# A change to a kernel

A Trainium2 kernel in raw Bass. Each change is traced through the code before it is run; then its result is given, and at the end why.

## The inputs

From the reference program:

~~~python
kernel_name = 'mk_gnn_resnorm_d4_gnn_r64_6b2bac'
~~~

The reference program's inputs, by name, type and shape:

~~~text
x: float32 [128, 768]
src: int32 [2048]
dst: int32 [2048]
edge_attr_32: float32 [2048, 32]
edge_type_3: int32 [2048]
node_type_6: int32 [128]
L0_gnn_W1: float32 [768, 6144]
L0_gnn_a_src1: float32 [8, 768]
L0_gnn_a_dst1: float32 [8, 768]
L0_gnn_b1: float32 [6144]
L0_gnn_W2: float32 [6144, 768]
L0_gnn_a_src2: float32 [1, 768]
L0_gnn_a_dst2: float32 [1, 768]
L0_gnn_b2: float32 [768]
L1_gnn_W_type: float32 [6, 768, 768]
L1_gnn_b_type: float32 [6, 768]
L1_gnn_msg_W1: float32 [1536, 768]
L1_gnn_msg_b1: float32 [768]
L1_gnn_msg_W2: float32 [768, 768]
L1_gnn_msg_b2: float32 [768]
L1_gnn_edge_W1: float32 [32, 192]
L1_gnn_edge_b1: float32 [192]
L1_gnn_edge_W2: float32 [192, 1]
L1_gnn_edge_b2: float32 [1]
L1_gnn_agg_W1: float32 [768, 768]
L1_gnn_agg_b1: float32 [768]
L1_gnn_agg_W2: float32 [768, 768]
L1_gnn_agg_b2: float32 [768]
L1_gnn_out_W: float32 [768, 768]
L1_gnn_out_b: float32 [768]
L1_gnn_ln_g: float32 [768]
L1_gnn_ln_b: float32 [768]
L2_gnn_W1: float32 [768, 2048]
L2_gnn_a1_src: float32 [4, 512]
L2_gnn_a1_dst: float32 [4, 512]
L2_gnn_b1: float32 [2048]
L2_gnn_W2: float32 [2048, 768]
L2_gnn_a2_src: float32 [1, 768]
L2_gnn_a2_dst: float32 [1, 768]
L2_gnn_b2: float32 [768]
L3_gnn_W1: float32 [3, 768, 768]
L3_gnn_q1: float32 [768, 4]
L3_gnn_k1: float32 [768, 4]
L3_gnn_b1: float32 [768]
L3_gnn_W2: float32 [3, 768, 768]
L3_gnn_q2: float32 [768, 1]
L3_gnn_k2: float32 [768, 1]
L3_gnn_b2: float32 [768]
~~~

## The kernel

This version passes the check below. Parts that the changes do not touch are left out, as marked.

~~~python
from contextlib import ExitStack
import concourse.bass as bass
from concourse import mybir
F32 = mybir.dt.float32
F32R = mybir.dt.float32r
BF16 = mybir.dt.bfloat16
F16 = mybir.dt.float16
I32 = mybir.dt.int32
U32 = mybir.dt.uint32
ALU = mybir.AluOpType
ACT = mybir.ActivationFunctionType
P = 128
D = 768
KT = D // P
HALF = D // 2
E = 2048
ET = E // P
EA = 32
H4 = D // 4
TYPES = 6
# ... lines 21 to 30 left out
RAW = 8
# ... lines 32 to 35 left out
CHUNK = 3 * D
NB = H0 * KT + H2 * (C2 // P) + 2 * KT
def build(nc, io, out):
    ctx = ExitStack()
    with ctx:
# ... lines 41 to 62 left out
        L1T = {}
# ... lines 64 to 96 left out
        X = sb("X", [P, D])
        xT = sb("xT", [P, D])
        lay = sb("lay", [P, 3, D])
        parts = sb("parts", [P, 8 * D + 3 * ET * P], F32R)
        G = sb("G", [P, 6, D])
        Hs = sb("Hs", [P, 2, D])
        tmp = sb("tmp", [P, 3, D])
        elT = sb("elT", [P, 3, D])
        bias = sb("bias", [P, 6, D])
        ident = sb("ident", [P, P])
# ... lines 107 to 117 left out
        idx = sb("idx", [P, 3, ET], I32)
        idf = sb("idf", [P, 2, ET])
        tyo = sb("tyo", [TYPES, P])
        sewr = sb("sewr", [1, P])
        ew = sb("ew", [P, ET])
        ewhl = sb("ewhl", [P, ET, 2], F32R)
# ... lines 124 to 130 left out
        qk = sb("qk", [P, KT, 8])
# ... lines 132 to 135 left out
        pq = parts[:, 0:4 * D].rearrange("p (a b) -> p a b", a=4)
        el = parts[:, 4 * D:8 * D].rearrange("p (a b) -> p a b", a=4)
        oh = parts[:, 8 * D:8 * D + 2 * ET * P].rearrange("p (t j n) -> p t j n", t=ET, j=2)
        ohe = parts[:, 8 * D + 2 * ET * P:8 * D + 3 * ET * P].rearrange("p (t n) -> p t n", t=ET)
        whi = parts[:, 0:2 * CHUNK].rearrange("p (s k c) -> p s k c", s=PARTS, k=3)
        wlo = parts[:, 2 * CHUNK:4 * CHUNK].rearrange("p (s k c) -> p s k c", s=PARTS, k=3)
        xhi = parts[:, 4 * CHUNK:4 * CHUNK + D]
        xlo = parts[:, 4 * CHUNK + D:4 * CHUNK + 2 * D]
        ohk = bias[:, 0:4, :].rearrange("p a b -> p (a b)").bitcast(BF16).rearrange("p (t n) -> p t n", t=ET)
        ohd = bias[:, 4:6, :].rearrange("p a b -> p (a b)")[:, 0:ET * P // 2].bitcast(BF16).rearrange("p (t n) -> p t n", t=ET)
        eW1 = bias[:, 5, D - 2 * H4:D - H4]
        eW2 = bias[:, 5, D - H4:D]
        ejunk = bias[:, 5, 0:H4]
        ea = lay[:, 0, 0:ET * EA].rearrange("p (t c) -> p t c", t=ET)
        hid = G[:, 0:4, :].rearrange("p a b -> p (a b)").rearrange("p (t c) -> p t c", t=ET)
        bst = Hs[0:NB, 1, 0:P]
        bty = Hs[0:TYPES, 1, :]
        b2row = elT[0:1, 0, :]
        rows = G[:, :, :].rearrange("p a b -> p (a b)").bitcast(I32)
        rowT = [rows[:, j * E:(j + 1) * E].rearrange("p (m t) -> p t m", t=ET) for j in range(2)]
        xm = [lay[:, j, :] for j in range(2)]
        hT = lay[:, 2, :]
        junk = tmp[:, 2, :]
        sc, wt, wtT = (att[:, j, :] for j in range(3))
        HP, AC, TP, SB = (ps(name) for name in ("HP", "AC", "TP", "SB"))
        def two(pair):
            return pair[:, :, 0:HALF]
        def ea_T(q):
            if q < 3:
                return lay[:, 1:3, :].rearrange("p a b -> p (a b)")[:, q * 512:(q + 1) * 512]
            return elT[:, 2, 0:512]
        def gather_pair(t):
# ... lines 168 to 173 stand in the diff
            return buf[:, h * HALF:(h + 1) * HALF]
        def block_of(pair, c):
# ... lines 176 to 181 stand in the diff
        def ev(name):
            if name not in made:
                made[name] = sem(name)
            return made[name]
        RN = REL * P
# ... lines 187 to 190 left out
        def weight3(v):
            return by_parity(tmp[:, 2, :], v)
        def weight3_T(v):
            return by_parity(Hs[:, 0, :], v)
        def bank3(v, j):
            return (SB, AC)[v % 2][:, j, 0:RN]
        G0, G0F, G2, G2F = 0, H0, H0 + 1, H0 + 1 + H2
        NG = G2F + 1
        FINALS = (G0F, G2F)
        def width(g):
            return C2 if G2 <= g < G2F else D
        def inner(g):
            return g if g <= G0F else g - 1
# ... lines 204 to 209 stand in the diff
        def hbuf(g):
            return Hs[:, g % 2, 0:width(g)]
        def dot_of(g, j):
            return alph[:, g % 2, j:j + 1]
        def hbank(g):
# ... lines 215 to 222 left out
        def w_of(n):
            k, c = shape_of(n)
            return raw[:, n % RAW, 0:k * c].rearrange("p (k c) -> p k c", k=k)
# ... lines 226 to 229 left out
        def half_of(k):
            n, h = SPLIT[k]
            return w_of(n)[:, :, h * HALF:(h + 1) * HALF]
        def chunk_part(n):
            return 0 if n in [L1D["out_W", 0]] + [L0W1[i, 0] for i in range(H0)] + [L3W[y, r, 0] for y in (1, 2) for r in range(REL)] else 1
        def first_halves(k):
            return sum(1 for n, h in SPLIT[:k + 1] if h == 0)
# ... lines 237 to 239 left out
        def bc(v):
            return v.partition_broadcast(P)
# ... lines 242 to 244 left out
        def _(sp):
            def chunk(n):
                if n < PIECED:
                    for j in range(3):
                        sp.dma_start(w_of(n)[:, j, :], chunks[n][:, j, :]).then_inc(raw_landed[n % RAW] if j == 2 else ev(f"piece{n}{j}"), 16)
                    return
                if n >= RAW:
                    sp.wait_ge(used, n - RAW + 1)
                sp.dma_start(w_of(n), chunks[n]).then_inc(raw_landed[n % RAW], 16)
            def load_bias(name):
                sp.dma_start(bias_of(name), bc(io[name])).then_inc(ev("ld_" + name), 16)
# ... lines 256 to 262 stand in the diff
                elif g == G0F:
                    a, b = io["L0_gnn_a_src2"][0], io["L0_gnn_a_dst2"][0]
                elif g < G2F:
                    a, b = io["L2_gnn_a1_src"][g - G2], io["L2_gnn_a1_dst"][g - G2]
# ... lines 267 to 274 stand in the diff
            for n in range(N):
                for g in range(4, G0F + 1):
                    if n == L0W1[g - 3, 1] + RAW + 2:
                        sp.wait_ge(ev("dots"), g - 2)
                        load_arow(g)
                if n == L0W1[5, 0]:
                    sp.wait_ge(ev("counted"), 1)
                    load_bias("L0_gnn_b2")
                if n == L1T[2, 0]:
                    sp.wait_ge(ev("summed"), H0)
                    sp.dma_start(bty, io["L1_gnn_b_type"]).then_inc(ev("ld_bty"), 16)
                if n == L1T[3, 1]:
                    sp.wait_ge(used, L0W2[6, 1] + 1)
                    sp.dma_start(b2row, io["L1_gnn_msg_b2"].rearrange("(a n) -> a n", a=1)).then_inc(ev("ld_b2row"), 16)
                if n == L1T[4, 0]:
                    sp.wait_ge(ev("dots"), G0F + 1)
                    sp.wait_ge(ev("ew_dot"), 1)
                    sp.dma_start(rows[:, 0:E], bc(io["src"])).then_inc(ev("ld_rows"), 16)
                    sp.dma_start(rows[:, E:2 * E], bc(io["dst"])).then_inc(ev("ld_rows"), 16)
                if n == L1T[4, 1]:
                    for name in ("L1_gnn_msg_b1", "L1_gnn_out_b", "L1_gnn_ln_g", "L1_gnn_ln_b"):
                        load_bias(name)
                if n == L1D["msg_W2", 0]:
                    sp.dma_start(qk[:, :, 0:H3], tiles(io["L3_gnn_q1"])).then_inc(ev("ld_qk"), 16)
                    sp.dma_start(qk[:, :, H3:2 * H3], tiles(io["L3_gnn_k1"])).then_inc(ev("ld_qk"), 16)
                if n == L2W1[0, 0]:
                    sp.wait_ge(ev("oh_made"), ET)
# ... lines 302 to 318 left out
                if n == 2:
                    sp.dma_start(bst[0:H0 * KT, :], rows_of("L0_gnn_b1")).then_inc(ev("ld_bst"), 16)
                    sp.dma_start(bst[H0 * KT:64, :], rows_of("L2_gnn_b1")).then_inc(ev("ld_bst"), 16)
                    sp.dma_start(bst[64:64 + KT, :], rows_of("L1_gnn_agg_b1")).then_inc(ev("ld_bst"), 16)
                    sp.dma_start(bst[64 + KT:64 + 2 * KT, :], rows_of("L1_gnn_agg_b2")).then_inc(ev("ld_bst"), 16)
                if n in (2, 3, 4):
                    load_arow(n - 1)
                if n == 20:
                    sp.dma_start(lay[:, 0, 0:ET * EA], io["edge_attr_32"].rearrange("(p t) c -> p (t c)", t=ET)).then_inc(ev("ld_edge"), 16)
                    sp.wait_ge(ev("edge_zeros"), 1)
                    sp.dma_start(eW1[0:EA, :], io["L1_gnn_edge_W1"]).then_inc(ev("ld_edge"), 16)
                    sp.dma_start(eW1[EA:EA + 1, :], io["L1_gnn_edge_b1"].rearrange("(a n) -> a n", a=1)).then_inc(ev("ld_edge"), 16)
                    sp.dma_start(eW2, bc(io["L1_gnn_edge_W2"].rearrange("n a -> (n a)"))).then_inc(ev("ld_edge"), 16)
                    sp.dma_start(eb2[:, :], bc(io["L1_gnn_edge_b2"])).then_inc(ev("ld_edge"), 16)
                    sp.dma_start(tyb[:, :], bc(io["node_type_6"])).then_inc(ev("ld_tyb"), 16)
            sp.wait_ge(ev("dots"), NG)
            sp.dma_start(G[:, 4, :], bc(io["L3_gnn_q2"].rearrange("d a -> (d a)"))).then_inc(ev("ld_qk2"), 16)
            sp.dma_start(G[:, 5, :], bc(io["L3_gnn_k2"].rearrange("d a -> (d a)"))).then_inc(ev("ld_qk2"), 16)
# ... lines 337 to 341 left out
        def _(pe):
            def wait_chunk(n):
                pe.wait_ge(raw_landed[n % RAW], 16 * (n // RAW + 1))
            def dense(outs, left, n, kts, start, stop, mid=None, halves_out=None):
                k, c = shape_of(n)
                w = w_of(n)
                if n < PIECED:
# ... lines 349 to 355 left out
                    last.then_inc(used, 1)
# ... lines 357 to 365 left out
                last.then_inc(used, 1)
            def split_half(o, n, h, start, stop):
# ... lines 368 to 370 left out
                for j in range(3):
                    kt = 3 * a + j
# ... lines 373 to 378 left out
                else:
                    last.then_inc(used, 1)
# ... lines 381 to 428 left out
            def turn(g):
# ... lines 430 to 434 left out
                pe.transpose(SB[:, 1, 0:P], wt, ident[:, :]).then_inc(ev("turned"), 1)
# ... lines 436 to 470 left out
            def count_edges():
                pe.wait_ge(ev("onehots"), ET)
# ... lines 473 to 484 left out
            def edge_hidden(n):
                if n < 2:
                    pe.wait_ge(ev("ea_out"), ET // 4 - 1 + n)
# ... lines 488 to 501 left out
            pe.transpose(SB[:, 1, 0:NB], bst, ident[0:NB, 0:NB]).then_inc(ev("bst"), 1)
# ... lines 503 to 537 left out
            edge_hidden(2)
            edge_hidden(3)
            turn(G0F)
            edge_hidden(4)
            gat_sum(G0F)
            edge_hidden(5)
# ... lines 544 to 570 stand in the diff
                    xt_ready(1, 0)
                    for s in range(ET):
                        last = pe.matmul(TP[:, 0, 0:2], ohe[:, s, :], ewhl[:, s, :], start=s == 0, stop=s == ET - 1)
                    last.then_inc(ev("sew_sum"), 1)
                if t == 4:
                    pe.wait_ge(ev("sew"), 1)
                    pe.matmul(TP[0:1, 0, 0:P], sew[:, :], ident[:, :], start=True, stop=True).then_inc(ev("sew_row"), 1)
            def left_h(kt):
                return hT[:, kt * P:(kt + 1) * P]
# ... lines 580 to 585 stand in the diff
            def gather(t):
                pe.wait_ge(ev("oh_made"), t + 1)
                if t >= 3:
                    pe.wait_ge(ev("relu_out"), t - 2)
                if t == 0:
                    pe.wait_ge(ev("sew_row_out"), 1)
# ... lines 592 to 595 left out
                for h in range(2):
# ... lines 597 to 599 left out
                    for m in range(4):
                        last = pe.matmul(gather_pair(t)[:, h, 0:HALF], oh[:, t, m // 2, :], half(pq[:, m, :], h),
                                         start=m == 0, stop=m == 3)
                last.then_inc(ev("gathered"), 1)
            def scatter(s):
                pe.wait_ge(ev("r_hi"), s + 1)
                pe.wait_ge(ev("r_lo"), s + 1)
                for h in range(2):
                    for m in range(2):
                        last = pe.matmul(AC[:, h, 0:HALF], ohe[:, s, :], half(el[:, 2 * (s % 2) + m, :], h),
                                         start=s == 0 and m == 0, stop=s == ET - 1 and m == 1)
                last.then_inc(ev("scattered"), 1)
            for t in range(ET + 2):
                if t < ET:
                    gather(t)
                if t == ET + 1:
                    pe.wait_ge(ev("ld_b2row"), 16)
                    pe.wait_ge(ev("relu_out"), ET - 1)
                    for c in range(KT):
                        pe.matmul(block_of(SB, c), b2row[:, c * P:(c + 1) * P], sewr[:, :], start=c % 3 == 0, stop=False,
                                  skip_group_check=True)
                if t >= 2:
                    scatter(t - 2)
            def product_T(j, pair, n0, right):
                for c in range(KT):
                    for kt in range(KT):
                        n = n0 + kt // 3
                        if c == 0:
                            if kt % 3 == 0:
                                wait_chunk(n)
                            if j == 1 and kt % 3 == 0:
                                pe.wait_ge(ev("chain0"), kt // 3 + 1)
                            if j == 2:
                                pe.wait_ge(ev("chain1"), kt + 1)
                        last = pe.matmul(block_of(pair, c), w_of(n)[:, kt % 3, c * P:(c + 1) * P], right[:, kt * P:(kt + 1) * P],
                                         start=kt == 0, stop=kt == KT - 1)
                        if c == KT - 1 and kt == 2:
                            last.then_inc(used, 1)
                    if c == 2:
                        last.then_inc(ev(f"product{j}"), 1)
                last.then_inc(used, 1)
            transposes(2, tmp[:, 0, :])
            n0 = L1D["msg_W2", 0]
            for a in range(2):
# ... lines 644 to 651 left out
                last.then_inc(used, 1)
# ... lines 653 to 784 left out
            def sum2(r0, r1, pair, h, n):
                pe.wait_ge(ev("turned2_out"), n)
                for r in range(r0, r1):
                    last = pe.matmul(pair[:, h, 0:HALF], weight3_T(H3)[:, r * P:(r + 1) * P], half(G[:, r, :], h),
# ... lines 789 to 793 left out
            spread2(0, 2, AC[:, 0, :], 2)
            xt_ready(4, 1)
            dense(halves(HP), left_x, L3W[2, 2, 1], range(3, 6), False, True, None, "xr_half")
            turn2(0, 2, AC[:, 1, :], 1)
            keep_busy(2, SB[:, 1, :])
            sum2(0, 2, TP, 0, 1)
            spread2(2, 3, SB[:, 0, :], 3)
            sum2(0, 2, TP, 1, 1)
            keep_busy(5, SB[:, 1, :])
            turn2(2, 3, SB[:, 1, :], 2)
            keep_busy(2, AC[:, 1, :])
# ... lines 805 to 808 left out
        def _(act):
            def xt_half(k, h, dest=xT):
                act.wait_ge(ev("ts_out"), 2 * k + h + 1)
                act.activation(half(dest, h), TP[:, h, 0:HALF], ACT.Copy).then_inc(ev(f"xt{h}"), 1)
            def hi(n, h):
                k = SPLIT.index((n, h))
                act.wait_ge(raw_landed[n % RAW], 16 * (n // RAW + 1))
                if k >= PARTS:
                    if SPLIT[k - PARTS][1] == 0:
                        act.wait_ge(ev("first_half"), first_halves(k - PARTS))
                    else:
                        act.wait_ge(used, SPLIT[k - PARTS][0] + 1)
                act.activation(hi_of(k), half_of(k), ACT.Copy).then_inc(ev("hi_made"), 1)
            def x_hi(k):
                for h in range(2):
                    act.wait_ge(ev("ts_out"), 2 * k + h + 1)
                    act.activation(half(xhi, h), TP[:, h, 0:HALF], ACT.Copy).then_inc(ev("x_hi"), 1)
# ... lines 826 to 828 left out
            def turned_out(g):
# ... lines 830 to 835 left out
                act.activation(wtT, SB[:, 1, 0:P], ACT.Copy).then_inc(ev("turned_out"), 1)
            def norm_half(k, last=False, summed=False):
                act.wait_ge(ev("shift"), k)
                src = HP[:, 1, 0:HALF] if summed else half(X[:, :], 1)
                act.activation(half(X[:, :], 1), src, ACT.Identity, bias=mv[:, 4:5], scale=mv[:, 3:4])\
                   .then_inc(ev("normed1" if last else "ts_src1"), 1)
            def h_out(g, n):
                act.wait_ge(used, n + 1)
# ... lines 844 to 850 stand in the diff
                o, i = (cols(hbuf(g)), two(HP)) if width(g) == D else (hbuf(g), hbank(g))
                act.activation(o, i, ACT.Copy).then_inc(ev("h_out"), 1)
            def final_out(g, n):
                f = 0 if g == G0F else 1
                act.wait_ge(ev("summed"), inner(g - 1) + 1)
                for h in range(2):
                    if h == 0:
                        act.wait_ge(ev("h2_half"), f + 1)
                    else:
                        act.wait_ge(used, n + 1)
                    act.activation(half(hbuf(g), h), AC[:, h, 0:HALF], ACT.Copy).then_inc(ev("final_out"), 1)
            def elu_exp(g):
                act.wait_ge(ev("zmin"), inner(g) + 1)
                c = width(g)
                act.activation(tmp[:, 1, 0:c], tmp[:, 1, 0:c], ACT.Exp).then_inc(ev("elu_exp"), 1)
            def ea_out(q):
                act.wait_ge(ev("ea_T"), q + 1)
                act.activation(ea_T(q)[0:EA, :], TP[0:EA, q % 2, :], ACT.Copy).then_inc(ev("ea_out"), 1)
# ... lines 869 to 878 left out
            for j, name in enumerate(("dst", "src", "edge_type_3")):
                act.dma_start(idx[:, j, :], io[name].rearrange("(p t) -> p t", t=ET)).then_inc(ev("ld_idx"), 16)
# ... lines 881 to 886 left out
            act.activation(xhi, xT[:, :], ACT.Copy).then_inc(ev("x_hi"), 1)
            h_out(0, L0W1[0, 1])
            act.wait_ge(ev("bst"), 1)
            act.activation(biasT[:, :], SB[:, 1, 0:NB], ACT.Copy).then_inc(ev("biasT"), 1)
# ... lines 891 to 913 left out
            for q in range(4):
                if q == 3:
                    act.wait_ge(used, L0W2[5, 1] + 1)
# ... lines 917 to 929 left out
            act.wait_ge(ev("xm"), 2)
            for h in range(2):
                xt_half(1, h)
            for n in range(6, 8):
                hid_out(n)
# ... lines 935 to 946 stand in the diff
                act.wait_ge(ev("q_sum"), h + 1)
                act.activation(half(pq[:, 2, :], h), half(tmp[:, 2, :], h), ACT.Copy).then_inc(ev("pq_hi"), 1)
            for t in range(ET):
                act.wait_ge(ev("gathered"), t + 1)
                if t >= 2:
                    act.wait_ge(ev("r_lo"), t - 1)
                act.activation(cols(tmp[:, t % 2, :]), two(gather_pair(t)), ACT.Relu, scale=ew[:, t:t + 1])\
# ... lines 954 to 957 left out
                act.activation(el[:, 2 * (t % 2), :], tmp[:, t % 2, :], ACT.Copy).then_inc(ev("r_hi"), 1)
            act.wait_ge(ev("scattered"), ET)
            act.wait_ge(ev("r_lo"), ET)
            act.activation(half(tmp[:, 0, :], 0), AC[:, 0, 0:HALF], ACT.Copy).then_inc(ev("ts_src0"), 1)
            xt_half(2, 0, xm[0])
# ... lines 963 to 965 left out
            for h in range(2):
                if h == 0:
                    act.wait_ge(ev("product0"), 1)
                else:
                    act.wait_ge(used, L1D["msg_W2", 1] + 1)
                act.activation(half(xm[1], h), SB[:, h, 0:HALF], ACT.Copy).then_inc(ev("chain0"), 1)
            for h in range(2):
                if h == 0:
                    act.wait_ge(ev("product1"), 1)
                else:
                    act.wait_ge(used, L1D["agg_W1", 1] + 1)
                for c in range(3 * h, 3 * h + 3):
                    act.activation(xm[0][:, c * P:(c + 1) * P], block_of(HP, c), ACT.Relu, bias=biasT[:, 64 + c:65 + c])\
                       .then_inc(ev("chain1"), 1)
            for h in range(2):
                act.wait_ge(ev("joined"), h + 1)
                act.activation(half(xhi, h), half(xm[1], h), ACT.Copy).then_inc(ev("x_hi"), 1)
# ... lines 983 to 1005 left out
            def xrT_out(r):
# ... lines 1007 to 1009 left out
                act.activation(cols(G[:, 3, :]), two(TP), ACT.Copy).then_inc(ev("xrT_out"), 1)
# ... lines 1011 to 1015 left out
            def turned3_out(v):
# ... lines 1017 to 1019 left out
                act.activation(weight3_T(v), bank3(v, 1), ACT.Copy).then_inc(ev("turned3_out"), 1)
# ... lines 1021 to 1024 left out
            for r in range(REL - 1):
                act.wait_ge(used, L3W[1, r, 1] + 1)
                if r == 0:
                    act.wait_ge(ev("dots"), NG)
                act.activation(cols(G[:, r, :]), two((HP, SB)[r]), ACT.Copy).then_inc(ev("xr_out"), 1)
# ... lines 1030 to 1036 left out
            for h in range(2):
                if h == 0:
                    act.wait_ge(ev("first_half"), first_halves(SPLIT.index((L3W[1, 2, 1], 0))))
                else:
                    act.wait_ge(used, L3W[1, 2, 1] + 1)
                act.activation(half(G[:, 2, :], h), HP[:, h, 0:HALF], ACT.Copy).then_inc(ev("xr_out"), 1)
                if h == 0:
                    xrT_out(1)
            for h in range(2):
# ... lines 1046 to 1048 left out
                act.activation(half(G[:, 3, :], h), TP[:, h, 0:HALF], ACT.Copy).then_inc(ev("xrT_out"), 1)
# ... lines 1050 to 1058 left out
            for h in range(2):
                act.wait_ge(ev("zmin3"), h + 1)
                act.activation(half(tmp[:, 1, :], h), half(tmp[:, 1, :], h), ACT.Exp).then_inc(ev("elu_exp3"), 1)
            x_hi(5)
            for h in range(2):
                act.wait_ge(ev("x_lo"), 4 + h)
                act.activation(half(xT[:, :], h), TP[:, h, 0:HALF], ACT.Copy).then_inc(ev(f"xt{h}"), 1)
# ... lines 1066 to 1068 left out
            for r in range(REL):
                if r < REL - 1:
                    act.wait_ge(used, L3W[2, r, 1] + 1)
                    act.activation(cols(G[:, r, :]), two((HP, SB)[r % 2]), ACT.Copy).then_inc(ev("xr_out"), 1)
                    continue
# ... lines 1074 to 1076 left out
                for h in range(2):
                    if h == 0:
                        act.wait_ge(ev("xr_half"), 1)
                    else:
                        act.wait_ge(used, L3W[2, r, 1] + 1)
                    act.activation(half(G[:, r, :], h), (HP, SB)[r % 2][:, h, 0:HALF], ACT.Copy).then_inc(ev("xr_out"), 1)
            act.wait_ge(ev("turned2"), 1)
            act.activation(weight3_T(H3)[:, 0:2 * P], AC[:, 1, 0:2 * P], ACT.Copy).then_inc(ev("turned2_out"), 1)
# ... lines 1085 to 1089 left out
            act.activation(weight3_T(H3)[:, 2 * P:RN], SB[:, 1, 0:P], ACT.Copy).then_inc(ev("turned2_out"), 1)
            norm_half(4, last=True)
        @block.vector
        def _(dve):
# ... lines 1094 to 1100 left out
            def lo(n, h):
                k = SPLIT.index((n, h))
                dve.wait_ge(ev("hi_made"), k + 1)
                dve.tensor_tensor(lo_of(k), half_of(k), hi_of(k).bitcast(F32), ALU.subtract).then_inc(ev("lo_made"), 1)
            def x_lo(k):
                for h in range(2):
                    dve.wait_ge(ev("x_hi"), 2 * k - 5 + h + 1)
                    dve.tensor_tensor(half(xlo, h), TP[:, h, 0:HALF], half(xhi, h).bitcast(F32), ALU.subtract).then_inc(ev("x_lo"), 1)
            def dots(g):
# ... lines 1110 to 1116 stand in the diff
                        dve.wait_ge(ev("final_out"), (2 if g == G2F else 0) + h + 1)
                        for j in range(2):
                            ins = dve.tensor_tensor_reduce(half(junk, h), half(hbuf(g), h), half(arow(g)[j], h), 1.0, 0.0,
                                                           ALU.mult, ALU.add, dot_of(g, 2 * h + j))
                            if h == 1 and j == 0:
# ... lines 1122 to 1127 left out
                for j in range(2):
                    ins = dve.tensor_tensor_reduce(junk[:, 0:c], hbuf(g), arow(g)[j], 1.0, 0.0, ALU.mult, ALU.add,
                                                   dot_of(g, j))
                    done(ins, ("asrc", "dots")[j])
            def scores(g):
                dve.wait_ge(ev("spread"), g + 1)
                done(dve.tensor_scalar(sc, SB[:, 0, 0:P], -1.0, dot_of(g, 1), ALU.mult, ALU.subtract), "scored")
# ... lines 1135 to 1144 left out
            def elu_in(g):
# ... lines 1146 to 1149 left out
                for b in range(2):
                    k0, k1 = 3 * b, min(3 * b + 3, c // P)
                    first = (g * KT if g < G0F else H0 * KT + (g - G2) * (C2 // P)) + k0
                    m = k1 - k0
                    ins = dve.tensor_tensor(three(tmp[:, 0, k0 * P:k1 * P]), three(TP[:, b, 0:m * P]),
# ... lines 1155 to 1159 left out
                done(dve.tensor_scalar(tmp[:, 1, 0:c], tmp[:, 0, 0:c], 0.0, None, ALU.min), "zmin")
            def elu_end(g):
                dve.wait_ge(ev("elu_exp"), inner(g) + 1)
                if inner(g) >= 3:
                    prior = L0W2[g - 3, 1] if g < G0F else (L0W2[inner(g) - 3, 1] if inner(g) - 3 < H0 else L2W2[0, 1])
                    dve.wait_ge(used, prior + 1)
                c = width(g)
                done(dve.scalar_tensor_tensor(elbuf(g), tmp[:, 1, 0:c], -1.0, tmp[:, 0, 0:c], ALU.add, ALU.max), "elu")
            def stats_half(h, src, bank=None):
                dve.bn_stats(st[:, h, :], half(src, h) if bank is None else bank).then_inc(ev("vector_step"), 1)
# ... lines 1170 to 1177 left out
            def norm_x(k, last=False, summed=False):
                stats_end(k)
                done(dve.scalar_tensor_tensor(mv[:, 4:5], mv[:, 0:1], -1.0, mv[:, 3:4], ALU.mult, ALU.mult), "shift")
                src = HP[:, 0, 0:HALF] if summed else half(X[:, :], 0)
# ... lines 1182 to 1187 left out
            def xt_half(k, dest=xT):
                dve.wait_ge(ev("ts_out"), 2 * k + 2)
                dve.tensor_copy(half(dest, 1), TP[:, 1, 0:HALF]).then_inc(ev("xt1"), 1)
# ... lines 1191 to 1206 left out
            def edge_logits():
                dve.wait_ge(ev("hid_out"), ET // 2)
# ... lines 1209 to 1250 left out
            dve.tensor_tensor(xlo, xT[:, :], xhi.bitcast(F32), ALU.subtract).then_inc(ev("x_lo"), 1)
# ... lines 1252 to 1287 left out
            done(dve.tensor_scalar(tyo[:, :], tyb[0:TYPES, :], iotap[0:TYPES, 0:1], None, ALU.is_equal), "tyo")
# ... lines 1289 to 1293 left out
            def masked(t, h):
                if t == 0:
                    dve.wait_ge(ev("ts_out"), 2 + h + 1)
                    x = TP[:, h, 0:HALF]
                else:
                    x = half(xT[:, :], h)
                dve.scalar_tensor_tensor(three(half(xm[t % 2], h)), tyb[:, :].unsqueeze(1).broadcast_to((P, 3, P)), float(t),
                                         three(x), ALU.is_equal, ALU.mult).then_inc(ev("xm"), 1)
            def edge_onehots(t):
                for j in range(2):
                    ins = dve.tensor_scalar(oh[:, t:t + 4, j, :], rowT[j][:, t:t + 4, :], iotap[:, 0:1], None, ALU.is_equal)
                ins.then_inc(ev("oh_made"), 4)
# ... lines 1306 to 1312 left out
            for t in range(ET):
                dve.tensor_scalar(ohe[:, t, :], iota[:, 0:P], idf[:, 0, t:t + 1], None, ALU.is_equal).then_inc(ev("ohe_made"), 1)
            edge_weights()
            dve.wait_ge(ev("ew_hi"), 1)
            dve.tensor_tensor(ewhl[:, :, 1], ew[:, :], ewhl[:, :, 0].bitcast(F32), ALU.subtract).then_inc(ev("ew_split"), 1)
            for t in range(2, TYPES):
# ... lines 1319 to 1337 stand in the diff
                    dve.wait_ge(ev("q_half"), 1)
                else:
                    dve.wait_ge(used, L1M[3] + 1)
                done(dve.tensor_tensor(half(tmp[:, 2, :], h), SB[:, h, 0:HALF], half(bias_of("L1_gnn_msg_b1"), h), ALU.add), "q_sum")
            for h in range(2):
                dve.wait_ge(ev("pq_hi"), 2 + h)
                dve.tensor_tensor(half(pq[:, 3, :], h), half(tmp[:, 2, :], h), half(pq[:, 2, :], h).bitcast(F32), ALU.subtract)\
                   .then_inc(ev("pq_lo"), 1)
            for h in range(2):
                step(dve.tensor_tensor(three(half(hT, h)), three(half(hT, h)),
                                       biasT[:, 70 + 3 * h:73 + 3 * h].unsqueeze(2).broadcast_to((P, 3, P)), ALU.add))
            for t in range(ET):
# ... lines 1350 to 1352 left out
                dve.tensor_tensor(el[:, 2 * (t % 2) + 1, :], tmp[:, t % 2, :], el[:, 2 * (t % 2), :].bitcast(F32), ALU.subtract)\
                   .then_inc(ev("r_lo"), 1)
            dve.wait_ge(ev("scattered"), ET)
            done(dve.tensor_copy(half(tmp[:, 0, :], 1), AC[:, 1, 0:HALF]), "ts_src1")
            xt_half(2, xm[0])
# ... lines 1358 to 1361 left out
            for h in range(2):
                if h == 0:
                    dve.wait_ge(ev("product2"), 1)
                else:
                    dve.wait_ge(used, L1D["agg_W2", 1] + 1)
                done(dve.tensor_tensor(half(xm[1], h), TP[:, h, 0:HALF], half(hT, h), ALU.add), "joined")
                dve.wait_ge(ev("x_hi"), 1 + h + 1)
                dve.tensor_tensor(half(xlo, h), half(xm[1], h), half(xhi, h).bitcast(F32), ALU.subtract).then_inc(ev("chain2"), 1)
            y = tmp[:, 0, :]
            for h in range(2):
                if h == 0:
                    dve.wait_ge(ev("first_half"), first_halves(SPLIT.index((L1D["out_W", 1], 0))))
                else:
                    dve.wait_ge(used, L1D["out_W", 1] + 1)
                step(dve.tensor_tensor(half(y, h), AC[:, h, 0:HALF], half(bias_of("L1_gnn_out_b"), h), ALU.add))
                stats_half(h, y)
            dve.wait_ge(ev("ld_L1_gnn_ln_g"), 16)
            stats_end(1, lambda: step(dve.scalar_tensor_tensor(y, y, mv[:, 0:1], bias_of("L1_gnn_ln_g"), ALU.subtract, ALU.mult)))
# ... lines 1380 to 1460 left out
            def scores2(n, r0, r1, bank, low):
                dve.wait_ge(ev("spread2"), n)
                s = score3(H3)[:, r0 * P:r1 * P]
                step(dve.scalar_tensor_tensor(s.rearrange("p (r n) -> p r n", n=P), bank[:, 0:(r1 - r0) * P].rearrange("p (r n) -> p r n", n=P),
                                              -1.0, qkn[:, 8, r0:r1].unsqueeze(2).broadcast_to((P, r1 - r0, P)), ALU.mult, ALU.subtract))
# ... lines 1466 to 1472 left out
            done(scores2(1, 0, 2, AC[:, 0, :], low), "lowest2")
# ... lines 1474 to 1489 left out
            for h in range(2):
                dve.wait_ge(ev("early_sum"), h + 1)
                step(dve.scalar_tensor_tensor(half(X[:, :], h), TP[:, h, 0:HALF], early_scale, half(X[:, :], h), ALU.mult, ALU.add))
# ... lines 1493 to 1495 left out
        def _(pool):
# ... lines 1497 to 1499 left out
            pool.memset(ident[:, :], 0.0).then_inc(ev("pool_step"), 1)
# ... lines 1501 to 1503 left out
            pool.memset(neghalf[:, :], -0.5).then_inc(ev("consts"), 1)
            pool.wait_ge(ev("pool_step"), 1)
            pool.affine_select(out=ident[:, :], in_=ident[:, :], compare_op=ALU.not_equal, fill=1.0, base=0,
                               pattern=[[-1, P]], channel_multiplier=1).then_inc(ev("consts"), 1)
            pool.memset(eW1, 0.0).then_inc(ev("edge_zeros"), 1)
# ... lines 1509 to 1515 stand in the diff
                    pool.partition_broadcast(arow(g)[j], vrow(g)[j]).then_inc(ev("vectors"), 1)
                pool.wait_ge(ev("vectors"), 2 * g)
            pool.memset(lay[:, 1:3, :], 0.0).then_inc(ev("ea_zeros"), 1)
            pool.wait_ge(ev("ea_zeros"), 1)
            pool.memset(lay[EA:EA + 1, 1:3, :], 1.0).then_inc(ev("ea_ones"), 1)
            pool.wait_ge(used, L0W2[5, 1] + 1)
# ... lines 1522 to 1524 left out
INPUTS = ["x", "src", "dst", "edge_attr_32", "edge_type_3", "node_type_6",
# ... lines 1526 to 1531 left out
def kernel(**inputs):
# ... lines 1533 to 1536 left out
    arrays, io = {}, {}
    for name in INPUTS:
        a = np.ascontiguousarray(inputs[name])
        arrays[name + "_dram"] = a
        io[name] = nc.dram_tensor(name + "_dram", a.shape, mybir.dt.from_np(a.dtype), kind="ExternalInput").ap()
    out = nc.dram_tensor("out_dram", (P, D), F32, kind="ExternalOutput").ap()
    build(nc, io, out)
    r = run_bass_kernel_spmd(nc, [arrays], core_ids=[0])
    return r.results[0]["out_dram"]
~~~

## The check

Each version is built for the chip and then run in the instruction-level simulator with its race detector on. The run must end, and the outputs must be finite and agree with the reference within bounds. A version can fail by a data race, a semaphore race, a deadlock, NaN or inf, wrong values, a read of memory that it has not written, or a refusal by the build. The simulator fills memory that was never written with NaN and refuses most reads of bytes that still belong to an earlier tile.

## Change 1, to the kernel above

~~~diff
--- before.py
+++ after.py
@@ -168,6 +168,8 @@
             return (TP, HP, SB)[t % 3]
         def hidden_bank(n):
             return (TP if n < 6 else SB)[:, n % 2, :]
+        def half_3(w, h):
+            return w[:, :, h * HALF:(h + 1) * HALF]
         def cols(buf):
             return buf.rearrange("p (h n) -> p h n", h=2)
         def half(buf, h):
@@ -176,6 +178,19 @@
             return pair[:, c // 3, (c % 3) * P:(c % 3 + 1) * P]
         def three(ap):
             return ap.rearrange("p (k n) -> p k n", n=P)
+        FT, TSLOTS = 2, 3
+        TYPED = [(t, a, h) for t in range(FT, TYPES - 1) for a, h in ((0, 0), (0, 1), (1, 0))]
+        TYPED += [(TYPES - 1, a, h) for a, h in ((0, 0), (1, 0), (0, 1))]
+        def typed_until(engine, k):
+            t, a, h = TYPED[k]
+            if h == 0:
+                engine.wait_ge(ev("typed"), sum(1 for u in TYPED[:k + 1] if u[2] == 0))
+            else:
+                engine.wait_ge(used, L1T[t, a] + 1)
+        def type_slot(k, j):
+            c = (2 * (k % TSLOTS) + j) * 3 * HALF
+            return parts[:, c:c + 3 * HALF].rearrange("p (k c) -> p k c", k=3)
+        xm_hi, xm_lo = (parts[:, TSLOTS * CHUNK + j * D:TSLOTS * CHUNK + (j + 1) * D] for j in range(2))
         raw_landed = [sem(f"raw_landed{i}") for i in range(RAW)]
         used = sem("used")
         made = {}
@@ -204,6 +219,8 @@
         def arow(g):
             return [G[:, 2 * (g % 3) + j, 0:width(g)] for j in range(2)]
         SPREAD = (1, 2, 3)
+        def loads_of(g):
+            return sum(1 for u in range(g % 3, g + 1, 3) if u not in SPREAD)
         def vrow(g):
             q = 32 * (g - SPREAD[0])
             return [lay[q:q + 1, 1 + j, :] for j in range(2)]
@@ -256,7 +273,7 @@
             def load_arow(g):
                 if g in SPREAD:
                     for j, name in enumerate(("L0_gnn_a_src1", "L0_gnn_a_dst1")):
-                        sp.dma_start(vrow(g)[j], io[name][g:g + 1, :]).then_inc(ev(f"arow{g}"), 16)
+                        sp.dma_start(vrow(g)[j], io[name][g:g + 1, :]).then_inc(ev(f"vrow{g}"), 16)
                     return
                 if g < G0F:
                     a, b = io["L0_gnn_a_src1"][g], io["L0_gnn_a_dst1"][g]
@@ -267,8 +284,8 @@
                 else:
                     a, b = io["L2_gnn_a2_src"][0], io["L2_gnn_a2_dst"][0]
                 src, dst = arow(g)
-                sp.dma_start(src, bc(a)).then_inc(ev(f"arow{g}"), 16)
-                sp.dma_start(dst, bc(b)).then_inc(ev(f"arow{g}"), 16)
+                sp.dma_start(src, bc(a)).then_inc(ev(f"arow{g % 3}"), 16)
+                sp.dma_start(dst, bc(b)).then_inc(ev(f"arow{g % 3}"), 16)
             def rows_of(name):
                 return io[name].rearrange("(a n) -> a n", n=P)
             sp.dma_start(X[:, :], io["x"]).then_inc(ev("ld_x"), 16)
@@ -544,27 +561,51 @@
             keep_busy(2, SB[:, 0, :])
             pe.wait_ge(ev("ld_bty"), 16)
             pe.wait_ge(ev("tyo"), 1)
-            for c in range(KT):
-                pe.matmul(block_of(AC, c), bty[:, c * P:(c + 1) * P], tyo[:, :], start=c % 3 == 0, stop=False,
-                          skip_group_check=True)
+            for h in range(2):
+                pe.matmul(AC[:, h, 0:HALF], tyo[:, :], half(bty, h), start=True, stop=False)
             pe.wait_ge(ev("hid_out"), 6)
             transposes(1, X)
             edge_hidden(6)
             edge_hidden(7)
+            def typed(t, a, h):
+                o, x, stop = AC[:, h, 0:HALF], xm[t % 2], t == TYPES - 1 and a == 1
+                if (t, a, h) in TYPED:
+                    k = TYPED.index((t, a, h))
+                    pe.wait_ge(ev("type_lo"), k + 1)
+                    pe.wait_ge(ev("xm_lo"), 2 * (t - FT) + a + 1)
+                    for j in range(3):
+                        c = (3 * a + j) * P
+                        pe.matmul(o, xm_hi[:, c:c + P], type_slot(k, 0)[:, j, :], start=False, stop=False)
+                        pe.matmul(o, xm_hi[:, c:c + P], type_slot(k, 1)[:, j, :], start=False, stop=False)
+                        last = pe.matmul(o, xm_lo[:, c:c + P], type_slot(k, 0)[:, j, :], start=False, stop=stop and j == 2)
+                    if h == 0:
+                        last.then_inc(ev("typed"), 1)
+                else:
+                    w = w_of(L1T[t, a])
+                    wait_chunk(L1T[t, a])
+                    pe.wait_ge(ev("xm"), 2 * t + a + 1)
+                    for j in range(3):
+                        c = (3 * a + j) * P
+                        last = pe.matmul(o, x[:, c:c + P], half(w[:, j, :], h), start=False, stop=stop and j == 2)
+                return last
+            def turn_nodes(h):
+                pe.wait_ge(ev("nodes"), h + 1)
+                if h == 0:
+                    pe.wait_ge(ev("sew_row_out"), 1)
+                for k in range(3 * h, 3 * h + 3):
+                    last = pe.transpose(block_of(TP, k), tmp[:, 0, k * P:(k + 1) * P], ident[:, :])
+                last.then_inc(ev("nodes_T"), 1)
             for t in range(TYPES):
-                for a in range(2):
-                    n = L1T[t, a]
-                    wait_chunk(n)
-                    pe.wait_ge(ev("xm"), 2 * t + a + 1)
-                    final = t == TYPES - 1 and a == 1
-                    for c in range(KT):
-                        for j in range(3):
-                            kt = 3 * a + j
-                            last = pe.matmul(block_of(AC, c), w_of(n)[:, j, c * P:(c + 1) * P], xm[t % 2][:, kt * P:(kt + 1) * P],
-                                             start=False, stop=final and j == 2, skip_group_check=True)
-                        if final and c == 2:
-                            last.then_inc(ev("typed_half"), 1)
-                    last.then_inc(used, 1)
+                if t < TYPES - 1:
+                    for a in range(2):
+                        typed(t, a, 0)
+                        typed(t, a, 1).then_inc(used, 1)
+                else:
+                    typed(t, 0, 0)
+                    typed(t, 1, 0)
+                    typed(t, 0, 1).then_inc(used, 1)
+                    turn_nodes(0)
+                    typed(t, 1, 1).then_inc(used, 1)
                 if t == 3:
                     pe.wait_ge(ev("ohe_made"), ET)
                     pe.wait_ge(ev("ew_split"), 1)
@@ -580,6 +621,8 @@
             for a in range(2):
                 pe.wait_ge(ev("hT"), a + 1)
                 dense(halves(HP), left_h, L1M[a], range(3 * a, 3 * a + 3), a == 0, a == 1)
+                if a == 0:
+                    turn_nodes(1)
             dense(halves(SB), left_h, L1M[2], range(0, 3), True, False)
             dense(halves(SB), left_h, L1M[3], range(3, 6), False, True, None, "q_half")
             keep_busy(6, TP[:, 1, :])
@@ -844,7 +887,7 @@
                 if g == 1:
                     act.wait_ge(ev("bst"), 1)
                 if g in (G2, G2 + 1):
-                    act.wait_ge(ev("typed_half"), 1)
+                    act.wait_ge(used, L1T[TYPES - 1, 1] + 1)
                     act.wait_ge(ev("summed_h"), 2)
                 elif inner(g) >= 2:
                     act.wait_ge(ev("summed"), inner(g) - 1)
@@ -935,12 +978,33 @@
             edge_weights()
             act.wait_ge(ev("ew_done"), 1)
             act.activation(ewhl[:, :, 0], ew[:, :], ACT.Copy).then_inc(ev("ew_hi"), 1)
-            act.wait_ge(ev("sew_row"), 1)
-            act.activation(sewr[:, :], TP[0:1, 0, 0:P], ACT.Copy).then_inc(ev("sew_row_out"), 1)
-            act.wait_ge(ev("typed_half"), 1)
-            act.activation(half(hT, 0), AC[:, 0, 0:HALF], ACT.Copy).then_inc(ev("hT"), 1)
-            act.wait_ge(used, L1T[TYPES - 1, 1] + 1)
-            act.activation(half(hT, 1), AC[:, 1, 0:HALF], ACT.Copy).then_inc(ev("hT"), 1)
+            def type_parts(t):
+                for k, (u, a, h) in enumerate(TYPED):
+                    if u != t:
+                        continue
+                    if h == 0:
+                        act.wait_ge(ev("xm"), 2 * t + a + 1)
+                        if t > FT:
+                            typed_until(act, TYPED.index((t - 1, a, 1 - a)))
+                        act.activation(half(xm_hi, a), half(xm[t % 2], a), ACT.Copy).then_inc(ev("xm_hi"), 1)
+                    n = L1T[t, a]
+                    act.wait_ge(raw_landed[n % RAW], 16 * (n // RAW + 1))
+                    if k >= TSLOTS:
+                        typed_until(act, k - TSLOTS)
+                    act.activation(type_slot(k, 0), half_3(w_of(n), h), ACT.Copy).then_inc(ev("type_hi"), 1)
+            for t in range(FT, TYPES):
+                type_parts(t)
+                if t == TYPES - 2:
+                    act.wait_ge(ev("sew_row"), 1)
+                    act.activation(sewr[:, :], TP[0:1, 0, 0:P], ACT.Copy).then_inc(ev("sew_row_out"), 1)
+            for h in range(2):
+                if h == 0:
+                    typed_until(act, TYPED.index((TYPES - 1, 1, 0)))
+                else:
+                    act.wait_ge(used, L1T[TYPES - 1, 1] + 1)
+                act.activation(half(tmp[:, 0, :], h), AC[:, h, 0:HALF], ACT.Copy).then_inc(ev("nodes"), 1)
+                act.wait_ge(ev("nodes_T"), h + 1)
+                act.activation(half(hT, h), TP[:, h, 0:HALF], ACT.Copy).then_inc(ev("hT"), 1)
             act.wait_ge(used, L1M[1] + 1)
             act.activation(cols(pq[:, 0, :]), two(HP), ACT.Copy).then_inc(ev("pq_hi"), 1)
             for h in range(2):
@@ -1110,7 +1174,7 @@
                 if g in SPREAD:
                     dve.wait_ge(ev("vectors"), 2 * g)
                 else:
-                    dve.wait_ge(ev(f"arow{g}"), 32)
+                    dve.wait_ge(ev(f"arow{g % 3}"), 32 * loads_of(g))
                 c = width(g)
                 if g in FINALS:
                     for h in range(2):
@@ -1319,19 +1383,29 @@
                 dve.wait_ge(used, L1T[t - 2, 1] + 1)
                 masked(t, 0)
                 masked(t, 1)
-                if t == 2:
-                    dve.wait_ge(ev("ld_rows"), 32)
-                if t < TYPES - 1:
-                    for s in range(8 * (t - 2), min(8 * (t - 2) + 8, ET), 4):
-                        edge_onehots(s)
+                for k, (u, a, h) in enumerate(TYPED):
+                    if u != t:
+                        continue
+                    if h == 0:
+                        dve.wait_ge(ev("xm_hi"), 2 * (t - FT) + a + 1)
+                        dve.tensor_tensor(half(xm_lo, a), half(xm[t % 2], a), half(xm_hi, a).bitcast(F32), ALU.subtract)\
+                           .then_inc(ev("xm_lo"), 1)
+                    dve.wait_ge(ev("type_hi"), k + 1)
+                    dve.tensor_tensor(type_slot(k, 1), half_3(w_of(L1T[t, a]), h), type_slot(k, 0).bitcast(F32), ALU.subtract)\
+                       .then_inc(ev("type_lo"), 1)
                 if t == 4:
                     dve.wait_ge(ev("sew_sum"), 1)
                     done(dve.tensor_reduce(sew[:, :], TP[:, 0, 0:2], mybir.AxisListType.X, ALU.add), "sew")
             for name in ("L1_gnn_out_b", "L1_gnn_ln_b"):
                 dve.wait_ge(ev("ld_" + name), 16)
                 step(dve.tensor_tensor(bias_of(name), bias_of(name), X[:, :], ALU.add))
+            dve.wait_ge(ev("ld_rows"), 32)
+            typed_until(dve, len(TYPED) - 1)
+            for t in range(0, 12, 4):
+                edge_onehots(t)
             dve.wait_ge(ev("pq_hi"), 1)
             dve.tensor_tensor(cols(pq[:, 1, :]), two(HP), cols(pq[:, 0, :].bitcast(F32)), ALU.subtract).then_inc(ev("pq_lo"), 1)
+            edge_onehots(12)
             dve.wait_ge(ev("ld_L1_gnn_msg_b1"), 16)
             for h in range(2):
                 if h == 0:
@@ -1509,7 +1583,7 @@
             pool.wait_ge(ev("consts"), 5)
             pool.wait_ge(ev("edge_zeros"), 1)
             for g in SPREAD:
-                pool.wait_ge(ev(f"arow{g}"), 32)
+                pool.wait_ge(ev(f"vrow{g}"), 32)
                 if g == 3:
                     pool.wait_ge(ev("weights"), 1)
                 for j in range(2):
~~~

### Trace

1. Hunks in diff order.
- `half_3`: a view helper.
- `FT, TSLOTS`, `TYPED`, `typed_until`, `type_slot`, `xm_hi`/`xm_lo`: new views of `parts`.
- `loads_of`, `vrow{g}`, `arow{g % 3}`: load semaphores are shared by residue, with matching waits on VectorE and Pool.
- PE: the bias matmul and typed matmuls now give nodes × features in `AC[:, h]`, and `turn_nodes` goes through TP.
- PE: `turn_nodes(1)` sits between the L1M denses.
- ACT: `h_out` waits on `used`; `type_parts`, the moved `sewr` copy, and `nodes`/`hT` copies.
- VectorE: `xm_lo` and `type_lo` in the t loop, with `edge_onehots` moved after it.

2. Bytes of `parts`, in elements. CHUNK = 2304. A slot part is 3*384 = 1152, so three slots of two parts fill 0..6912. `xm_hi` is 6912..7680 and `xm_lo` 7680..8448. `oh` is 6144..10240 (256 per t) and `ohe` 10240..12288. So the new views overlap whi/wlo (0..9216), pq, el and `oh` for t < 9, but not `ohe` or `xhi` (9216 up). Growth is zero.

3. Can the first slot write hit PE still reading whi/wlo? ACT's first write waits `xm` >= 5. VectorE raises that after `used >= L1T[0, 1] + 1`, and the tensor-engine page of the Trainium skill says matmuls complete in program order. All earlier split reads are over.

4. `TYPED` indices: t=2 has 0,1,2 = (0,0),(0,1),(1,0); t=3 has 3..5; t=4 has 6..8; t=5 has 9=(0,0), 10=(1,0), 11=(0,1). PE issues the same order. `typed` increments only on h == 0, giving 1 at k=0, 2 at k=2, 3 at k=3, 4 at k=5, 7 at k=9, 8 at k=10. `typed_until(k)` counts exactly those. No matmul takes two increments: h=1 calls only get `used`.

5. Slot reuse. k=3 waits k=0, `typed` >= 1. k=7 waits TYPED[4]=(3,0,1), `used >= L1T[3,0]+1`. k=11 waits TYPED[8]=(4,1,0), `typed` >= 6. PE read slot k only after `type_lo >= k+1`, so VectorE's read of the hi part is over too. VectorE's write of part 1 follows `type_hi >= k+1`, which comes after that ACT wait. No overlap is left.

6. `xm_hi` half a at t=3: a=0 waits index (2,0,1), the last reader of columns 0..383; a=1 waits (2,1,0), the last split reader of the upper half, since (2,1,1) reads plain `xm`. For t=5 the indices (4,0,1) and (4,1,0) exist. `xm_lo` follows `xm_hi` count 2*(t-2)+a+1, and PE waits the same number: 1,2 at t=2, 7,8 at t=5. `masked(t)` overwrites `xm[t%2]` after `used >= L1T[t-2,1]+1`; ACT's reads of it precede `xm_lo`, which PE awaited.

7. Raw chunks: SP refills a slot after `used`. PE raises that for (t,a) after both halves. ACT and VectorE reads of the slot precede `type_lo`. At t=5, `typed(5,1,0)` precedes the `used` of (5,0); chunk (5,1) needs only its own slot, eight back, so no cycle.

8. Values: bias is `tyo[6,128]` transposed times `bty` half, giving nodes × 384 with `start=True` per bank. Contributions are hi·hi, hi·lo and lo·hi, or plain FP32. Bank 0 stops at (5,1,0), bank 1 at (5,1,1), both a == 1 as `stop` requires. Each is a separate bank, so the zero-region rule of the PSUM page costs nothing. 384 FP32 fit one bank. Split operands are both F32R, plain ones as before. The transposed block k puts features on partitions, which is what `left_h(kt)` reads and what `biasT[:, 70+3h...]` adds to.

9. TP bank 0: the `sew_row` matmul writes it, ACT reads, and `turn_nodes(0)` waits `sew_row_out`. Bank 1: its earlier readers are `masked(0,1)` (PE waited `xm` >= 2) and ACT's `xt_half(1,1)`, queued before the `nodes` copies on a strict FIFO engine; `nodes >= 2` covers it. Afterwards `keep_busy(6, TP[:, 1, :])` follows `dense` a=1, which waited `hT` >= 2. ACT reads `AC[:, 0]` while PE writes `AC[:, 1]`: different banks.

10. Cycle over the tail? ACT: nodes 1, wait `nodes_T` 1, hT 1, wait `used`, nodes 2, wait `nodes_T` 2, hT 2. PE: (5,0,1), `turn_nodes(0)`, (5,1,1), `dense` a=0 on hT 1, `turn_nodes(1)` on nodes 2, `dense` a=1 on hT 2. Each wait is met by an earlier entry.

11. Cycle over `sew`? PE after t=3 raises `sew_sum`; VectorE reads it after its t=4 splits, which need ACT's `type_parts(4)`. ACT waits `sew_row` only after those; PE raises it after t=4. ACT then makes t=5 parts. VectorE at t=5 needs `used` for t=3 only. Progress holds.

12. `tmp[:, 0, :]` is newly written by ACT. Earlier VectorE users precede `type_lo`, which the `typed` count implies; earlier PE readers are in order. The next writer, the gather Relu at t=0, follows ACT's `nodes_T >= 2`. Uses in omitted lines cannot be seen.

13. One-hots: `typed_until(dve, 11)` is `used >= L1T[5,0]+1`. PE's order puts (5,0,0), (5,1,0), (5,0,1) before that increment, so no split read of 6144..8448 remains; (5,1,1) reads raw and xm. Onehots 12..15 occupy 9216..10240, untouched by slots. `ld_rows` >= 32 is waited before the first read of `rowT`. SP rewrites G for layer 2 after `oh_made >= ET`, and `gather(t)` waits `t + 1`. L1M and L1D chunks are issued before SP's wait, if the omitted chunk order is as the names suggest.

14. Residue semaphores. `loads_of`: g=0 gives 1; 4→1, 5→1, 6→2, 7→2, 8→2, then 9→3 if H0 is 8. SP's load of g waits `dots >= g - 2`, meaning dots(g-3), whose own wait took the full count. Hence no two loads share a semaphore in flight, the hazard the DMA page warns of. Layer-2 loads are in omitted lines, but they reuse G by the same residue. SPREAD rows moved to `vrow{g}` on both sides.

15. `h_out` for G2 replaces `typed_half` by the later `used` count, met before that head's chunk. The `typed_half` increment is gone, and every printed wait on it is gone too.

16. Forecast: no fault follows from the printed lines. The riskiest new access is `edge_onehots(0)`–`(8)` over slot 2, `xm_hi` and `xm_lo`, closed by `typed_until(dve, len(TYPED) - 1)`. Remaining risk lies in omitted users of `tmp[:, 0, :]` and omitted layer-2 loads. The version is expected to pass.

Verdict before the run: it passes the check (chance of passing: 86 in 100).

### Result

The version passed the check. It also gave the right result on a Trainium2 chip.

## Why change 1 passed

A near version failed with a semaphore race:

~~~text
SemaphoreRace: DVE (I-2826) waits for semaphore $114 arow0 >= 32, which can be met by SP (I-59) (incremented it to 16), SP (I-60) (incremented it to 32) and also by SP (I-72) (incremented it to 48), SP (I-73) (incremented it to 64): on hardware the wait may pass after either.
~~~

From that version to this one:

~~~diff
--- before.py
+++ after.py
@@ -220,4 +220,6 @@
             return [G[:, 2 * (g % 3) + j, 0:width(g)] for j in range(2)]
         SPREAD = (1, 2, 3)
+        def loads_of(g):
+            return sum(1 for u in range(g % 3, g + 1, 3) if u not in SPREAD)
         def vrow(g):
             q = 32 * (g - SPREAD[0])
@@ -272,5 +274,5 @@
                 if g in SPREAD:
                     for j, name in enumerate(("L0_gnn_a_src1", "L0_gnn_a_dst1")):
-                        sp.dma_start(vrow(g)[j], io[name][g:g + 1, :]).then_inc(ev(f"arow{g % 3}"), 16)
+                        sp.dma_start(vrow(g)[j], io[name][g:g + 1, :]).then_inc(ev(f"vrow{g}"), 16)
                     return
                 if g < G0F:
@@ -1173,5 +1175,5 @@
                     dve.wait_ge(ev("vectors"), 2 * g)
                 else:
-                    dve.wait_ge(ev(f"arow{g % 3}"), 32 * (g // 3 + 1))
+                    dve.wait_ge(ev(f"arow{g % 3}"), 32 * loads_of(g))
                 c = width(g)
                 if g in FINALS:
@@ -1582,5 +1584,5 @@
             pool.wait_ge(ev("edge_zeros"), 1)
             for g in SPREAD:
-                pool.wait_ge(ev(f"arow{g % 3}"), 32 * (g // 3 + 1))
+                pool.wait_ge(ev(f"vrow{g}"), 32)
                 if g == 3:
                     pool.wait_ge(ev("weights"), 1)
~~~

The likeliest break was sharing one load semaphore per residue. The row loads for g = 1, 2 and 3 are issued at `if n in (2, 3, 4)` with no printed wait on `dots`, so g = 3 can be in flight beside g = 0.

In the near version the SPREAD loads incremented `ev(f"arow{g % 3}")`. Thus g = 0 raised arow0 to 16 and 32 (I-59, I-60), and g = 3 raised it to 48 and 64 (I-72, I-73), with nothing ordering the later pair after the wait for 32 or after the two increments which that wait counted. The message names this wait and both pairs. The DMA page gives the rule: two DMAs in flight on one semaphore can fill each other's count.

Here `.then_inc(ev(f"vrow{g}"), 16)` gives each SPREAD row its own semaphore, with Pool waiting on 32. VectorE's `32 * loads_of(g)` counts only the remaining loads: 32 for g = 0, 4, 5 and 64 for g = 6, 7, 8. From g = 4, SP waits `ev("dots"), g - 2`, so g = 6 is issued after dots of g = 3, hence after the wait for g = 0. Likewise g = 7 and 8 follow dots of g = 4 and 5. The earlier kernel was safe through one `arow{g}` per head.

The trace in hindsight. The forecast was right. Step 14 decided it: it recounted `loads_of`, tied `dots >= g - 2` to dots(g-3), and noted that SPREAD rows moved to `vrow{g}`. It did not single out the g = 0 against g = 3 pair that the near version hit, and its closing ranked a one-hot access as riskiest.

One reason in step 14 is false for g = 4, 5 and 6: dots(g-3) is then dots of a SPREAD head, which waits on `vectors` and not on the residue's `arow` count. For g = 6 the cover is the earlier dots of g = 0, and g = 4 and 5 are the first loads on their semaphores, so the step's conclusion stands. Steps 12, 13, 14 and 15 lean on left-out lines: other users of `tmp[:, 0, :]`, the chunk order and the rewrite of G, the layer-2 loads with the value of `H0`, and the head chunk order. The pass settles those doubts for the checker; the right result on a chip shows no harm in that run.

To carry over. When several DMA loads are merged onto one semaphore, list every load that increments it and check, where a wait counts only some of them, that each later increment is ordered after the earlier count's wait or after the increments which that wait counts; loads that fail this can get their own semaphore, as `vrow{g}` does here, with the thresholds recounted.
